# A change to a kernel

A Trainium2 kernel in raw Bass. Each change is traced through the code before it is run; then its result is given, and at the end why.

## The inputs

From the reference program:

~~~python
kernel_name = 'mk_xattn_seq_d2_seqx_r4_65af5c'
~~~

The reference program's inputs, by name, type and shape:

~~~text
x: float32 [4, 1024, 256]
ctx_1024: float32 [4, 154, 256]
L0_xattn_Wq1: float32 [256, 256]
L0_xattn_Wkv1: float32 [256, 512]
L0_xattn_Wo1: float32 [256, 256]
L0_xattn_bo1: float32 [256]
L0_xattn_Wq2: float32 [256, 256]
L0_xattn_Wkv2: float32 [256, 512]
L0_xattn_Wo2: float32 [256, 256]
L0_xattn_bo2: float32 [256]
L0_xattn_Wff1: float32 [256, 2048]
L0_xattn_bff1: float32 [2048]
L0_xattn_Wff2: float32 [1024, 256]
L0_xattn_bff2: float32 [256]
L0_xattn_ln1_s: float32 [256]
L0_xattn_ln1_b: float32 [256]
L0_xattn_ln2_s: float32 [256]
L0_xattn_ln2_b: float32 [256]
L0_xattn_ln3_s: float32 [256]
L0_xattn_ln3_b: float32 [256]
L1_xattn_Wq: float32 [256, 256]
L1_xattn_bq: float32 [256]
L1_xattn_Wk: float32 [256, 256]
L1_xattn_bk: float32 [256]
L1_xattn_Wv: float32 [256, 256]
L1_xattn_bv: float32 [256]
~~~

## The kernel

This version passes the check below. Parts that the changes do not touch are left out, as marked.

~~~python
from contextlib import ExitStack
import concourse.bass as bass
from concourse import mybir
F32 = mybir.dt.float32
BF16 = mybir.dt.bfloat16
ALU = mybir.AluOpType
ACT = mybir.ActivationFunctionType
AX_X = mybir.AxisListType.X
P = 128
B, S, D = 4, 1024, 256
H, DH = 16, 16
KD = D // P
CTX = 154
CT = CTX // 2
NCT = B * 2
CH = 256
TT = CH // P
NCH = B * S // CH
G = 4
W = P // G
NG = B * H // G
QH, QW = 2, 512
KT = S // P
STEPS = QH * KT
SLOTS = 2 * STEPS
NQ = S // P
PAIRS = G * NQ
# ... lines 28 to 32 left out
PART_AT = ((0, 1, 2), (2, 1, 0))
STACK = ((0, 1, 0), (1, 2, 2))
ROWS = 6 * DH
SHIFT = 2
# ... lines 37 to 43 stand in the diff
def stages(n):
    return (n < NCH,) + tuple(0 <= n - lag < NCH for lag in (MAX_LAG, ATT_LAG, MID_LAG, CROSS_LAG, LAST_LAG))
ON = 1
SEGMENTS = [(0, 4), (4, 6), (6, 8), (8, 10), (10, 12), (12, 16), (16, 20), (20, 22), (22, 24), (24, 26), (26, 27)]
def share(total, slot, at):
    if slot < at[0] or total == 0:
        return 0
    return 1 + min(total - 1, max(0, -(-(total - 1) * (slot + 1 - at[1]) // (at[2] - at[1]))))
def max_tiles(at):
    place = at + 1 - SUB * MAX_FROM
    early, late = SUB * (MAX_MID - MAX_FROM), SUB * (MAX_END - MAX_MID)
# ... lines 55 to 57 left out
def xattn_kernel(nc, t, out):
    ctx = ExitStack()
    with ctx:
# ... lines 61 to 66 left out
        parts_s = nc.dram_tensor("parts_s", (2, B * P * 3, KD, S), BF16).ap()
        v_s = nc.dram_tensor("v_s", (B * S, H * W), F32).ap()
        o1_s = nc.dram_tensor("o1_s", (B * H * W, S), F32).ap()
        q2_s = nc.dram_tensor("q2_s", (NCH * P * 3, KD, CH), BF16).ap()
        o2_s = nc.dram_tensor("o2_s", (NCH * H * W, CH), F32).ap()
        k2_s = nc.dram_tensor("k2_s", (P * 3, B, KD * CTX), BF16).ap()
        v2_s = nc.dram_tensor("v2_s", (B * CTX, H * W), F32).ap()
        kp_s = nc.dram_tensor("kp_s", (D, B * CTX), F32).ap()
        vp_s = nc.dram_tensor("vp_s", (B * CTX, D), F32).ap()
# ... lines 76 to 79 left out
        wo1 = sb("wo1", [P, KD, D])
        wq2 = sb("wq2", [P, KD, D])
# ... lines 82 to 99 left out
        vg = [sb(f"vg{u}", [P, KT, G * W]) for u in range(2)]
# ... lines 101 to 117 left out
        oT = sb("oT", [P, KD, CH])
# ... lines 119 to 127 left out
        q2st_full = sb("q2st", [P, H, CH], BF16)
        q2st = q2st_full[0:ROWS + SHIFT, :, :]
        k2st = sb("k2st", [ROWS + SHIFT, H, CTX], BF16)
        v2 = sb("v2", [CT, 2, H * W])
        kpT = sb("kpT", [P, KD, CTX])
        vp = sb("vp", [CT, 2, D])
        mx2 = sb("mx2", [P, H, TT])
        sh2_hi = sb("sh2_hi", [H * TT, P], BF16)
        sh2_lo = sb("sh2_lo", [H * TT, P], BF16)
# ... lines 137 to 146 left out
        den_c = [sb(f"den_c{i}", [P, H * CH // P]) for i in range(2)]
        p3 = th[:, :, 0:CTX]
        p3T = gb[0:CT, :, :]
        oT_rows, den_rows, oT2_rows = [x[:, :, :].rearrange("p k s -> p (k s)").rearrange(
            "p (i d) -> p i d", i=TT) for x in (oT, den, oT2)]
# ... lines 152 to 157 left out
        ctxT = [hT[:, 4:8, :].rearrange("p a q -> p (a q)")[:, 0:B * CTX],
                q2_parts[:, :, :].rearrange("p t n -> p (t n)").bitcast(F32)[:, 0:B * CTX]]
        kp_all = probs2_full[:, 4:8, :].rearrange("p a q -> p (a q)")[:, 0:KD * B * CTX].rearrange(
            "p (k n) -> p k n", k=KD)
        k2_part = [q2st_full[:, :, :].rearrange("p h s -> p (h s)")[:, i * KD * B * CTX:(i + 1) * KD * B * CTX].rearrange(
            "p (b k n) -> p b k n", b=B, k=KD) for i in range(3)]
        k2_rest = o_sb[:, :, 0:B * CTX // 2].rearrange("p f (b n) -> p f b n", n=CTX)
        ps_max = [ps(f"ps_max{i}", [P, 512]) for i in range(2)]
        ps_s = [ps(f"ps_s{i}", [P, 512]) for i in range(2)]
        ps_o = ps("ps_o", [P, 512])
# ... lines 168 to 173 stand in the diff
        s_load = sem("setup_pre_loaded")
        s_load2 = sem("setup_rest_loaded")
        s_const = sem("setup_constants")
        s_ct = sem("setup_ctx_turned")
# ... lines 178 to 200 left out
        def loop_sem(name):
            loop_sems.append(sem(name))
            return loop_sems[-1]
# ... lines 204 to 215 left out
        a_mid = [loop_sem("pre_q_mid"), loop_sem("pre_k_mid")]
        a_lo = [loop_sem("pre_q_lo"), loop_sem("pre_k_lo")]
        a_v = loop_sem("pre_v")
        a_vc = loop_sem("pre_v_copied")
# ... lines 220 to 225 stand in the diff
        g_mT = loop_sem("att_max_turned")
        g_shi = loop_sem("att_shift_hi")
        g_slo = loop_sem("att_shift_lo")
# ... lines 229 to 241 left out
        c_on = [loop_sem(f"post_o_normed{i}") for i in range(2)]
        c_wo = [loop_sem(f"post_wo{i}") for i in range(2)]
# ... lines 244 to 248 left out
        c_xn = [loop_sem(f"post_normalised{i}") for i in range(2)]
        c_T = [loop_sem(f"post_turned{i}") for i in range(3)]
        c_y = [loop_sem(f"post_y{i}") for i in range(3)]
        c_q2 = loop_sem("post_q2")
        c_q2f = loop_sem("mid_q2_copied")
# ... lines 254 to 260 left out
        c_mx = loop_sem("post_max")
# ... lines 262 to 289 left out
        Q2F = 6
        def q2_heads(f):
            h0 = 3 * (f % Q2F)
            return f // Q2F, h0, min(3, H - h0)
        def within(v, hi):
            return v if isinstance(v, int) else nc.s_assert_within(
                v, 0, hi, skip_runtime_bounds_check_because="the loops' bounds are fixed by the shapes")
# ... lines 297 to 304 left out
                        body(pair * 2 + u, u, stages(n0 + u), stages(n0 + u - 1)[2], stages(n0 + u + 1))
        def walk(n, flags, pre, mid, cross, last, att_work, max_work, tail, loads=lambda slot: None,
                 late_last=False):
# ... lines 308 to 314 stand in the diff
                    yield from pre(n)
                yield from work
            chains = [
                (last(n - LAST_LAG) if has_last else iter(()), LAST_STEPS * has_last, LAST_AT),
                (cross(n - CROSS_LAG) if has_cross else iter(()), CROSS_STEPS * has_cross, CROSS_AT),
                (pre_mid(), PRE_STEPS * has_pre + MID_STEPS * has_mid, PRE_AT),
            ]
            def advance(i, slot, place=0, places=1):
                work, total, at = chains[i]
                at = [x * places for x in at]
                now = slot * places + place
                for _ in range(share(total, now - 1, at), share(total, now, at)):
                    next(work)
            for slot in range(SLOTS):
                for place in range(SUB):
                    if has_max:
                        max_work(SUB * slot + place)
                    if place == 0 and has_att:
                        att_work(slot)
                    if place == 1 and not late_last:
                        advance(0, slot)
                    if place == 2:
                        advance(2, slot)
                        if late_last:
                            advance(0, slot)
                        loads(slot)
                    advance(1, slot, place, SUB)
            tail()
            assert all(next(work, None) is None for work, _, _ in chains)
        block = ctx.enter_context(nc.Block())
        @block.sync
        def _(sp):
# ... lines 347 to 356 left out
            at = 0
            for name in VECTORS:
                rows = t[name].shape[0] // P
                sp.dma_start(cols_n[at:at + rows, :], t[name].rearrange("(k p) -> k p", p=P)).then_inc(s_load, 16)
                at += rows
            for dst, name in ((wq1, "Wq1"), (wkv1, "Wkv1")):
                sp.dma_start(dst[:, :, :], wt(t["L0_xattn_" + name])).then_inc(s_load, 16)
            loads = [
# ... lines 365 to 368 left out
                (wo1[:, :, :], wt(t["L0_xattn_Wo1"])), (wq2[:, :, :], wt(t["L0_xattn_Wq2"])),
# ... lines 370 to 375 left out
            for dst, src in loads:
                sp.dma_start(dst, src).then_inc(s_load2, 16)
# ... lines 378 to 391 left out
            def wait(of, count):
                sp.wait_ge(of, count)
                sp.sem_inc(p_sp, 1)
            def pre(p):
                for _ in range(4):
                    yield
                wait(a_T, ON + p + 1)
                load_x((p + 1) % NCH)
                for _ in range(3):
                    yield
                b, c = within(p // (S // CH), B - 1), p % (S // CH)
                for kind in range(2):
                    wait(a_lo[kind], ON + p + 1)
                    sp.dma_start(parts_s[kind].rearrange("(b p t) k (c s) -> b c p (t k) s", b=B, p=P, s=CH)[b, c],
                                 qk_parts[kind][:, :, :].rearrange("p t (k s) -> p (t k) s", k=KD)).then_inc(a_qkst, 16)
                wait(a_vc, ON + p + 1)
                sp.dma_start(v_s.rearrange("(c i p) n -> c p i n", i=TT, p=P)[p],
                             v_sb[:, :, :, :].rearrange("p i h w -> p i (h w)")).then_inc(a_vst, 16)
                yield
# ... lines 411 to 419 stand in the diff
                        "(b a j x) k s -> b a k x j s", b=B, a=2, j=G)[b, a, k]).then_inc(g_stack, 16)
                    for i, part in enumerate(STACK[kind]):
# ... lines 422 to 431 stand in the diff
            def load_den(which, rows):
                dram, tile = packed(which, rows)
                sp.dma_start(tile, dram).then_inc(c_den[which], 16)
# ... lines 435 to 445 left out
            def mid(o, has_pre):
                b, c = within(o // (S // CH), B - 1), o % (S // CH)
                wait(c_q2, ON + o)
                wait(c_x[0], ON + o)
                sp.dma_start(x0[:, :, :], t["x"].rearrange("b s d -> (b s) d").rearrange(
                    "(c i p) d -> c p i d", i=TT, p=P)[o]).then_inc(c_x0, 16)
                for i in range(QH):
                    wait(g_ost[i], ON + (o // (S // CH) + 1) * (H // G) * 16)
                rows = o1_s.rearrange("(b r) (c s) -> b c r s", b=B, s=CH)[b, c]
                load_den(0, rows)
                load_sums(oT, rows, c_in)
                yield
                wait(c_rd[0], ON + o + 1)
                store_inv(0, rows)
                yield
                wait(c_inv[0], ON + (o + 1) * 16)
                load_inv(den, rows, c_in)
                for _ in range(MID_STEPS - 3):
                    yield
                wait(c_q2lo, ON + o + 1)
                sp.dma_start(q2_s.rearrange("(o p t) k s -> o p (t k s)", p=P, t=3)[o],
                             q2_parts[:, :, :].rearrange("p t n -> p (t n)")).then_inc(c_q2st, 16)
                yield
            def load_cross(o):
                b = within(o // (S // CH), B - 1)
                wait(c_s, ON + o * H)
                wait(c_q2st, ON + (o + 1) * 16)
                q2, k2 = [x.rearrange("x (e k) s -> x e (k s)", k=KD) for x in (q2st, k2st[:, :, :])]
                sp.dma_start(q2[0:3 * DH, :, :], q2_s.rearrange("(o e x) k s -> o x e (k s)", o=NCH, e=H // KD)[o]
                             ).then_inc(c_q2stack, 16)
                sp.dma_start(k2[0:3 * DH, :, :], k2_s.rearrange("(e x) b n -> b x e n", e=H // KD)[b]
                             ).then_inc(c_kv, 16)
                for i in range(3):
# ... lines 479 to 482 left out
                    sp.dma_start(k2[rows, :, :], k2_s.rearrange(
                        "(e d t) b n -> b t d e n", e=H // KD, t=3)[b, STACK[1][i]]).then_inc(c_kv, 16)
                wait(c_av, ON + o * 4)
                sp.dma_start(v2[:, :, :], v2_s.rearrange("(b a p) n -> b p a n", b=B, p=CT)[b]).then_inc(c_kv, 16)
            def cross(o):
                for _ in range(14):
                    yield
                wait(c_slo, ON + o + 1)
                for row_, part in ((ROWS, sh2_hi), (ROWS + 1, sh2_lo)):
                    sp.dma_start(q2st[row_:row_ + 1, :, :].rearrange("a h (i p) -> a (h i) p", i=TT),
                                 part[:, :]).then_inc(c_shl, 16)
                for _ in range(11):
                    yield
                store_o2(o, 0)
                for _ in range(10):
# ... lines 498 to 500 left out
            def store_o2(o, e):
                wait(c_o, ON + o * 4 + 2 * e + 2)
# ... lines 503 to 506 left out
            def load_last_den(o):
                wait(c_ost, ON + (o + 1) * 32)
                load_den(1, o2_rows(o))
            def store_last_inv(o):
                wait(c_rd[1], ON + o + 1)
                store_inv(1, o2_rows(o))
            def load_last(o):
                wait(c_s3, ON + o)
                load_sums(oT2, o2_rows(o), c_o2)
                sp.dma_start(kpT[:, :, :], kp_s.rearrange("(k p) (b n) -> b p k n", p=P, b=B)[
                    within(o // (S // CH), B - 1)]).then_inc(c_o2, 16)
            def load_last_inv(o):
                wait(c_qp, ON + o)
                wait(c_inv[1], ON + (o + 1) * 16)
                load_inv(den2, o2_rows(o), c_o2)
                wait(c_av3, ON + o)
                sp.dma_start(vp[:, :, :], vp_s.rearrange("(b a p) n -> b p a n", b=B, p=CT)[
                    within(o // (S // CH), B - 1)]).then_inc(c_o2, 16)
            def last(o):
                for _ in range(LAST_STEPS - 1):
                    yield
                wait(c_out, ON + (o + 1) * 2)
# ... lines 529 to 531 left out
            def body(n, u, flags, att_before, after):
                has_max, has_att = flags[1:3]
                grp, m = n - ATT_LAG, n - MAX_LAG
                def store_o(group, qh):
# ... lines 536 to 547 stand in the diff
                                         part[:, :]).then_inc(g_shl, 16)
                def att_work(slot):
# ... lines 550 to 555 stand in the diff
                        for at, step in ((DEN_LOAD, load_last_den), (DEN_INV, store_last_inv),
                                         (LAST_LOAD, load_last), (SLOTS - 1, load_last_inv)):
                            if slot == at:
# ... lines 559 to 564 stand in the diff
        @block.gpsimd
        def _(pool):
            nc.gpsimd.memset(ident[:, :], 0.0).then_inc(s_const, 1)
            pool.wait_ge(s_const, 1)
# ... lines 569 to 575 left out
            def context():
# ... lines 577 to 582 left out
                for f in range(4):
                    k, bs = f // 2, slice((f % 2) * B // 2, (f % 2 + 1) * B // 2)
# ... lines 585 to 595 left out
            def parts(x, part, at, copied, hi_ready, rest_ready, mid_ready, lo_ready, count):
                hi, mid, lo = [part[:, i, :] for i in at]
# ... lines 598 to 602 left out
                nc.gpsimd.tensor_copy(mid, x[:, :]).then_inc(mid_ready, 1)
                pool.wait_ge(mid_ready, ON + count)
                nc.gpsimd.tensor_tensor(lo, x[:, :], mid, ALU.subtract).then_inc(lo_ready, 1)
            def pre(p):
                yield
                rstd(pre_mv, pre_ve, pre_rs, a_mv, a_ve, a_rs, p + 1)
                for _ in range(3):
# ... lines 610 to 616 left out
            def add_bias(dst, x, bias, done):
                for i in range(TT):
                    last = nc.gpsimd.tensor_tensor(dst[:, i, :], x[:, i, :], bias[:, :], ALU.add)
                last.then_inc(done, 1)
            def mid(o, has_pre):
                yield
                pool.wait_ge(c_x0, ON + (o + 1) * 16)
                add_bias(x0, x0, bo1, c_xb[0])
                for _ in range(3):
                    yield
                rstd(mv[0], ve[0], rs[0], c_mv[0], c_ve[0], c_rs[0], o + 1)
                for _ in range(3):
                    yield
                pool.wait_ge(c_q2st, ON + o * 16)
                parts(q2_f, q2_parts, PART_AT[0], c_q2f, c_q2hi, c_q2rest, c_q2mid, c_q2lo, o + 1)
                yield
                yield
# ... lines 634 to 636 left out
            def last_by(u):
                def last(o):
                    pool.wait_ge(c_outst, ON + o * 16)
                    add_bias(xb, x1[u], bo2, c_xb[1])
                    for _ in range(4):
                        yield
                    rstd(mv[1], ve[1], rs[1], c_mv[1], c_ve[1], c_rs[1], o + 1)
                    yield
                    pool.wait_ge(c_x[1], ON + o + 1)
                    add_bias(xb, x2, bff2, c_xb[2])
                    for _ in range(LAST_STEPS - 5):
                        yield
                return last
# ... lines 650 to 656 left out
        def _(act):
# ... lines 658 to 690 left out
            def pre(p):
# ... lines 692 to 696 left out
                for i in range(2):
# ... lines 698 to 700 left out
                    nc.scalar.copy(qk_parts[i][:, PART_AT[i][0], :], ps_pre[:, :]).then_inc(a_hi[i], 1)
                    nc.scalar.copy(qk_f[i][:, :], ps_pre[:, :]).then_inc(a_f[i], 1)
                    yield
                act.wait_ge(a_vst, ON + p * 16)
                act.wait_ge(a_v, ON + p + 1)
                nc.scalar.copy(v_sb[:, :, :, 0:DH].rearrange("p i h d -> p (i h) d"),
                               ps_pre[:, :].rearrange("p (n d) -> p n d", d=DH)).then_inc(a_vc, 1)
                yield
                yield
            def mid(o, has_pre):
                for _ in range(6):
                    yield
                act.wait_ge(c_T[0], ON + o + 1)
                affine(oT, ps_pre, 1, c_y[0])
                yield
                act.wait_ge(c_q2, ON + o + 1)
                act.wait_ge(c_q2lo, ON + o)
                act.wait_ge(c_q2st, ON + o * 16)
                nc.scalar.copy(q2_parts[:, PART_AT[0][0], :], ps_pre[:, :]).then_inc(c_q2hi, 1)
                nc.scalar.copy(q2_f[:, :], ps_pre[:, :]).then_inc(c_q2f, 1)
                yield
                yield
            def cross_by(spare):
                def cross(o):
                    for _ in range(16):
                        yield
                    for h in range(H):
                        act.wait_ge(c_s, ON + o * H + h + 1)
                        act.wait_ge(c_av, ON + o * 4 + max(0, h // G - 1))
                        nc.scalar.activation(probs2[:, h % 8, :], cross_banks[spare][h % 2][0:CT, :], ACT.Exp,
                                             scale=SCALE).then_inc(c_e, 1)
                        yield
                        if h % G == 0 and h or h == H - 1:
                            g = max(0, h - 1) // G
                            if g == 0:
                                act.wait_ge(c_ost, ON + o * 32)
                            act.wait_ge(c_av, ON + o * 4 + g + 1)
                            nc.scalar.copy(o2_sb[:, g // 2, (g % 2) * CH:(g % 2 + 1) * CH],
                                           ps_cross[:, 0:CH]).then_inc(c_o, 1)
                            yield
                return cross
            def last_by(spare):
                def last(o):
                    for _ in range(6):
                        yield
                    act.wait_ge(c_T[1], ON + o + 1)
                    affine(den2, ps_last, 2, c_y[1])
                    yield
                    for m in range(FM):
                        bank = last_banks[spare][m % 2]
                        act.wait_ge(c_f1, ON + o * FM + m + 1)
                        act.wait_ge(c_h, ON + o * FM + max(0, m - 1))
                        nc.scalar.activation(th[:, m % 2, :], bank[:, CH:2 * CH], ACT.Tanh, scale=GELU_A / 2,
                                             bias=b_tanh[:, m:m + 1]).then_inc(c_th, 1)
                        nc.scalar.activation(gb[:, m % 2, :], bank[:, CH:2 * CH], ACT.Identity, scale=0.5,
                                             bias=b_half[:, m:m + 1]).then_inc(c_gb, 1)
                        yield
                    for _ in range(5):
                        yield
                    act.wait_ge(c_T[2], ON + o + 1)
                    nc.scalar.copy(den2[:, :, :].rearrange("p k s -> p (k s)"), ps_last[:, :]).then_inc(c_y[2], 1)
                    yield
                    act.wait_ge(c_qp, ON + o + 1)
                    for k in range(KD):
                        nc.scalar.activation(oT2[:, k, :], ps_last[:, k * CH:(k + 1) * CH], ACT.Identity,
                                             bias=bql[:, k:k + 1]).then_inc(c_qpb, 1)
                    yield
                    yield
                    act.wait_ge(c_nm3, ON + o + 1)
                    for i in range(TT):
                        nc.scalar.activation(p3[:, i, :], ps_last[:, i * CH:i * CH + CTX], ACT.Exp,
                                             bias=nm3[:, i:i + 1], accum_out=sum3[:, i:i + 1]).then_inc(c_e3, 1)
                    yield
                    act.wait_ge(c_pT, ON + o + 1)
                    nc.scalar.copy(p3T[:, :, :].rearrange("p a s -> p (a s)"), ps_last[0:CT, :]).then_inc(c_pTc, 1)
                    yield
                    yield
                    yield
                return last
            def body(n, u, flags, att_before, after):
                grp = n - ATT_LAG
                def exp_tile(c, j):
                    act.wait_ge(g_s, ON + grp * 64 + c * G + j + 1)
                    act.wait_ge(g_av, ON + grp * STEPS + max(0, c - 1))
                    nc.scalar.activation(probs[:, c % 2, j, :], ps_s[j % 2][:, :], ACT.Exp, scale=SCALE).then_inc(g_e, 1)
                def o_copy(qh):
                    act.wait_ge(g_av, ON + grp * STEPS + (qh + 1) * KT)
                    act.wait_ge(g_ost[qh], ON + grp * 16)
                    nc.scalar.copy(o_sb[:, qh, :], ps_o[:, :]).then_inc(g_o, 1)
                def att_work(slot):
# ... lines 791 to 795 left out
                def tail():
# ... lines 797 to 803 left out
        def _(dve):
            for tile in (kst[0], kst[1], k2st):
                nc.vector.memset(tile[ROWS:ROWS + SHIFT, :, :], 1.0).then_inc(s_ones, 1)
            def context():
# ... lines 808 to 810 left out
                for f in range(4):
# ... lines 812 to 815 left out
                    nc.vector.tensor_tensor(k2_rest[:, f % 2, :, :], ps_s[f % 2][:, 0:half].rearrange(
                        "p (b n) -> p b n", n=CTX), k2_part[0][:, bs, k, :], ALU.subtract).then_inc(s_k2rest, 1)
# ... lines 818 to 832 left out
            def pre(p):
# ... lines 834 to 839 left out
                for _ in range(6):
# ... lines 841 to 844 left out
            def norm_o(which, sums, invs):
                o_flat = sums[:, :, :].rearrange("p k s -> p (k s)")
                nc.vector.tensor_tensor(o_flat, o_flat, invs[:, :, :].rearrange("p k s -> p (k s)"),
                                        ALU.mult).then_inc(c_on[which], 1)
# ... lines 849 to 853 left out
            def mid_by(u, has_last):
                def mid(o, has_pre):
                    yield
                    invert(0, o)
                    yield
                    yield
                    dve.wait_ge(c_in, ON + (o + 1) * 64)
                    norm_o(0, oT, den)
                    yield
                    dve.wait_ge(c_wo[0], ON + o + 1)
                    if has_last:
                        dve.wait_ge(c_xb[1], ON + o - LAST_LAG + MID_LAG + 1)
                    residual(0, x1[u], ps_pre, x0, o)
                    stats(x1[u], st[0], mv[0], c_st[0], c_mv[0], o * 2)
                    yield
                    dve.wait_ge(c_rs[0], ON + o + 1)
                    normalise(den_rows, x1[u], mv[0], rs[0], c_xn[0])
                    for _ in range(4):
                        yield
                return mid
            def cross_by(spare):
                def cross(o):
                    yield
# ... lines 877 to 883 stand in the diff
                    negative(ps_cross[0:H * TT, 0:P], sh2_hi, sh2_lo, c_shi, c_slo, o + 1)
                    for _ in range(CROSS_STEPS - 13):
                        yield
                return cross
            def last_by(spare):
                def last(o):
# ... lines 890 to 895 left out
                    dve.wait_ge(c_wo[1], ON + o + 1)
# ... lines 897 to 900 left out
                    normalise(oT2_rows, x2, mv[1], rs[1], c_xn[1])
                    yield
                    yield
                    for m in range(FM):
# ... lines 905 to 909 left out
                        nc.vector.scalar_tensor_tensor(hT[:, m, :], last_banks[spare][m % 2][:, 0:CH], bff1[:, m:m + 1],
                                                       th[:, m % 2, :], ALU.add, ALU.mult).then_inc(c_h, 1)
                        yield
                    for _ in range(4):
# ... lines 914 to 920 left out
                    nc.vector.tensor_reduce(mx3[:, :], ps_last[:, :].rearrange("p (i n) -> p i n", i=TT)[:, :, 0:CTX],
# ... lines 922 to 937 left out
            def negative(src, hi, lo, hi_done, lo_done, count):
                nc.vector.tensor_scalar(hi[:, :], src, -1.0, None, ALU.mult).then_inc(hi_done, 1)
                dve.wait_ge(hi_done, ON + count)
                nc.vector.scalar_tensor_tensor(lo[:, :], src, -1.0, hi[:, :], ALU.mult, ALU.subtract).then_inc(lo_done, 1)
            def body(n, u, flags, att_before, after):
                m = n - MAX_LAG
                def max_work(at):
                    for i in range(max_tiles(at - 1), max_tiles(at)):
                        dve.wait_ge(g_mt, ON + m * 2 * PAIRS + i + 1)
                        nc.vector.tensor_reduce(mxh[:, i // 2, i % 2:i % 2 + 1], ps_max[i % 2][:, :], AX_X,
                                                ALU.max).then_inc(g_mx, 1)
# ... lines 949 to 955 stand in the diff
                def inverses(slot):
                    if after[5] and slot == DEN_INV:
                        invert(1, n + 1 - LAST_LAG)
                walk(n, flags, pre, mid_by(1 - u, flags[5]), cross_by(not flags[2]), last_by(not flags[2]),
                     lambda slot: None, max_work, lambda: None, inverses, late_last=True)
# ... lines 961 to 964 left out
        def _(pe):
            mm = nc.tensor.matmul
# ... lines 967 to 971 left out
            def context():
# ... lines 973 to 988 left out
                half = B * CTX // 2
                for f in range(4):
# ... lines 991 to 993 left out
                    for k in range(KD):
                        last = mm(ps_s[f % 2][:, 0:half], wkv2[:, k, m * P:(m + 1) * P], ctxT[k][:, span],
# ... lines 996 to 999 left out
                    for k in range(KD):
                        last = mm(ps_w[f % 2][:, 0:half], wlT[:, 1, k, m * P:(m + 1) * P], ctxT[k][:, span],
# ... lines 1002 to 1004 left out
                for c in range(NCT):
                    if c >= 3:
                        pe.wait_ge(s_vpb, c - 2)
                    for k in range(KD):
                        mm(ps_w[c % 3][0:CT, 0:D], ctxT[k][:, c * CT:(c + 1) * CT], wkv2[:, k, D:2 * D],
                           start=(k == 0), stop=(k == KD - 1))
                    for k in range(KD):
                        last = mm(ps_w[c % 3][0:CT, D:2 * D], ctxT[k][:, c * CT:(c + 1) * CT], wlT[:, 2, k, :],
# ... lines 1013 to 1016 left out
            def turn(bank, x):
                for k in range(KD):
                    for i in range(TT):
                        last = nc.tensor.transpose(bank[:, k * CH + i * P:k * CH + (i + 1) * P],
                                                   x[:, i, k * P:(k + 1) * P], ident[:, :])
                return last
            def project(bank, w, y):
                for m in range(KD):
                    for k in range(KD):
                        last = mm(bank[:, m * CH:(m + 1) * CH], w[:, k, m * P:(m + 1) * P], y[:, k, :],
                                  start=(k == 0), stop=(k == KD - 1))
                return last
            def project_rows(bank, y, w):
                for i in range(TT):
                    for k in range(KD):
# ... lines 1032 to 1044 stand in the diff
                    pe.wait_ge(a_y, ON + (p + 1) * 2)
                    project(ps_pre, wq1, pre_yT).then_inc(a_p[0], 1)
                    yield
                    pe.wait_ge(a_f[0], ON + p + 1)
                    project(ps_pre, wkv1, pre_yT).then_inc(a_p[1], 1)
                    yield
                    pe.wait_ge(a_f[1], ON + p + 1)
                    project_rows(ps_pre, pre_yT, wkv1[:, :, D:2 * D]).then_inc(a_v, 1)
# ... lines 1053 to 1076 stand in the diff
                    for f in range(2 * Q2F):
                        if f == 0:
                            pe.wait_ge(c_q2stack, ON + (o + 1) * 64)
# ... lines 1080 to 1089 stand in the diff
                    pe.wait_ge(c_mx, ON + (o + 1) * 2 * Q2F)
                    nc.tensor.transpose(ps_cross[0:H * TT, 0:P], mx2[:, :, :].rearrange("p h i -> p (h i)"),
                                        ident[:, :]).then_inc(c_mT, 1)
                    for _ in range(3):
                        yield
                    for h in range(H):
                        if h == 0:
                            pe.wait_ge(c_shl, ON + (o + 1) * 32)
                        elif h % G == 1 and h > 1 and not spare:
                            pe.wait_ge(c_o, ON + o * 4 + h // G)
                        else:
                            pe.wait_ge(c_e, ON + o * H + h - spare)
                        at = h % (H // KD) * KD + h // (H // KD)
                        for a in range(2):
                            last = mm(cross_banks[spare][h % 2][0:CT, a * CH:(a + 1) * CH], k2st[:, at, a * CT:(a + 1) * CT],
                                      q2st[:, at, :], start=True, stop=True)
                        last.then_inc(c_s, 1)
                        yield
                        if h % G == 0 and h or h == H - 1:
                            g = max(0, h - 1) // G
                            pe.wait_ge(c_e, ON + o * H + h + 1)
                            if spare:
                                pe.wait_ge(c_o, ON + o * 4 + g)
                            for a in range(2):
                                for j in range(G):
                                    i = G * g + j
                                    last = mm(ps_cross[j * W:(j + 1) * W, 0:CH],
# ... lines 1117 to 1121 left out
            def last_by(spare):
                def last(o):
                    for _ in range(3):
                        yield
                    pe.wait_ge(c_on[1], ON + o + 1)
                    pe.wait_ge(c_out, ON + o * 2)
                    project_rows(ps_last, oT2, wo2).then_inc(c_wo[1], 1)
# ... lines 1129 to 1131 left out
                    pe.wait_ge(c_xn[1], ON + (o + 1) * 2)
                    turn(ps_last, oT2_rows).then_inc(c_T[1], 1)
                    yield
                    pe.wait_ge(c_y[1], ON + (o + 1) * 2)
                    for m in range(FM):
                        if m > spare:
                            pe.wait_ge(c_h, ON + o * FM + m - spare)
                        for part in range(2):
                            for k in range(KD):
                                last = mm(last_banks[spare][m % 2][:, part * CH:(part + 1) * CH],
# ... lines 1142 to 1146 left out
                    for q in range(4):
                        i = q // 2
                        for m in range((q % 2) * FM // 2, (q % 2 + 1) * FM // 2):
                            last = mm(ps_last[:, i * D:(i + 1) * D], hT[:, m, i * P:(i + 1) * P], wff2[:, m, :],
# ... lines 1151 to 1156 left out
                    turn(ps_last, x2).then_inc(c_T[2], 1)
                    yield
                    pe.wait_ge(c_y[2], ON + o + 1)
                    project(ps_last, wlT[:, 0, :, :], den2).then_inc(c_qp, 1)
                    yield
                    pe.wait_ge(c_qpb, ON + (o + 1) * 2)
                    for i in range(TT):
                        for k in range(KD):
                            last = mm(ps_last[:, i * CH:i * CH + CTX], oT2[:, k, i * P:(i + 1) * P], kpT[:, k, :],
# ... lines 1166 to 1177 left out
                    for i in range(TT):
                        for a in range(2):
                            last = mm(ps_last[:, i * D:(i + 1) * D], p3T[:, a, i * P:(i + 1) * P], vp[:, a, :],
# ... lines 1181 to 1185 left out
            def body(n, u, flags, att_before, after):
                grp, m = n - ATT_LAG, n - MAX_LAG
                def max_work(at):
                    qs, ks = qst[u], kst[u]
# ... lines 1190 to 1201 stand in the diff
                    qh, kt = divmod(c, KT)
                    if c == 0 and j == 0:
                        pe.wait_ge(g_shl, ON + (grp + 1) * 32)
                    pe.wait_ge(g_e, ON + grp * 64 + max(0, c * G + j - 1))
                    mm(ps_s[j % 2][:, :], kst[1 - u][:, j, kt * P:(kt + 1) * P],
                       qst[1 - u][:, j, qh * QW:(qh + 1) * QW], start=True, stop=True).then_inc(g_s, 1)
# ... lines 1208 to 1213 stand in the diff
                        last = mm(ps_o[j * W:(j + 1) * W, :], vg[1 - u][:, kt, j * W:(j + 1) * W],
                                  probs[:, c % 2, j, :], start=(kt == 0), stop=(kt == KT - 1),
                                  tile_position=(0, j * W))
                    last.then_inc(g_av, 1)
                def att_work(slot):
                    c, pair = divmod(slot, 2)
                    scores(c, 2 * pair)
                    scores(c, 2 * pair + 1)
                    if pair == 0 and c > 0:
                        values(c - 1)
# ... lines 1224 to 1230 stand in the diff
VECTORS = ["L0_xattn_bff1"] + [f"L0_xattn_ln{i + 1}_{c}" for c in "sb" for i in range(3)] + [
    "L1_xattn_bq", "L1_xattn_bk"]
N_FIRST = len(VECTORS) + 2
# ... lines 1234 to 1238 left out
def kernel(**inputs):
# ... lines 1240 to 1250 left out
    out = nc.dram_tensor("out_dram", (B, S, D), _mybir.dt.from_np(_np.dtype("float32")), kind="ExternalOutput").ap()
# ... lines 1252 to 1254 left out
~~~

## The check

Each version is built for the chip and then run in the instruction-level simulator with its race detector on. The run must end, and the outputs must be finite and agree with the reference within bounds. A version can fail by a data race, a semaphore race, a deadlock, NaN or inf, wrong values, a read of memory that it has not written, or a refusal by the build. The simulator fills memory that was never written with NaN and refuses most reads of bytes that still belong to an earlier tile.

## Change 1, to the kernel above

~~~diff
--- before.py
+++ after.py
@@ -37,7 +37,7 @@
 MAX_LAG, ATT_LAG, MID_LAG, CROSS_LAG, LAST_LAG = 4, 5, 9, 10, 11
 PRE_STEPS, MID_STEPS, CROSS_STEPS, LAST_STEPS = 8, 9, 36, 27
 PRE_AT, CROSS_AT, LAST_AT = (1, 5, 22), (0, 0, 24), (1, 1, 32)
-CROSS_LOAD, DEN_LOAD, DEN_INV, LAST_LOAD = 26, 25, 27, 29
+CROSS_LOAD, DEN_LOAD, DEN_INV, LAST_LOAD, V_LOAD = 26, 25, 27, 29, 8
 SUB = 3
 MAX_FROM, MAX_MID, MAX_END, MAX_TURN = 4, 14, 29, 29
 MAX_EARLY = 21
@@ -168,6 +168,7 @@
         ps_last = ps("ps_last", [P, 512])
         ps_cross = ps("ps_cross", [P, 512])
         ps_pre = ps("ps_pre", [P, 512])
+        cross_max_banks = ([ps_cross, ps_pre], ps_s)
         cross_banks = ([ps_cross, ps_cross], ps_s)
         last_banks = ([ps_last, ps_last], [ps_last, ps_max[0]])
         ps_w = [ps_last, ps_cross, ps_max[0]]
@@ -220,6 +221,7 @@
         a_qkst = loop_sem("pre_parts_stored")
         a_vst = loop_sem("pre_v_stored")
         g_stack = loop_sem("att_stacks_loaded")
+        g_v = loop_sem("att_values_loaded")
         g_mt = loop_sem("att_max_tile")
         g_mx = loop_sem("att_max")
         g_mp = loop_sem("att_max_of_pairs")
@@ -308,7 +310,7 @@
             has_pre, has_max, has_att, has_mid, has_cross, has_last = flags
             def pre_mid():
                 work = mid(n - MID_LAG, has_pre) if has_mid else iter(())
-                for _ in range(2 * has_mid):
+                for _ in range(3 * has_mid):
                     next(work)
                     yield
                 if has_pre:
@@ -411,9 +413,7 @@
             def load_stacks(m, par):
                 b, k, a = within(m // G, B - 1), (m % G) // 2, m % 2
                 wait(a_qkst, ON + (b + 1) * (S // CH) * 32)
-                wait(a_vst, ON + (b + 1) * (S // CH) * 16)
-                later = not isinstance(m, int) or m >= 2
-                if later:
+                if not isinstance(m, int) or m >= 2:
                     wait(g_s, ON + (m - 1) * 64)
                 for kind, stack in ((0, qst), (1, kst)):
                     sp.dma_start(stack[par][0:3 * DH, :, :], parts_s[kind].rearrange(
@@ -422,10 +422,12 @@
                         sp.dma_start(stack[par][(3 + i) * DH:(4 + i) * DH, :, :], parts_s[kind].rearrange(
                             "(b a j d t) k s -> b a k t d j s", b=B, a=2, j=G, t=3)[b, a, k, part]
                                      ).then_inc(g_stack, 16)
-                if later:
+            def load_values(m, par):
+                wait(a_vst, ON + (m // G + 1) * (S // CH) * 16)
+                if not isinstance(m, int) or m >= 2:
                     wait(g_av, ON + (m - 1) * STEPS)
-                src = v_s.rearrange("(b k p) (g n) -> b g p k n", b=B, p=P, g=H // G)
-                sp.dma_start(vg[par][:, :, :], src[b, m % G]).then_inc(g_stack, 16)
+                sp.dma_start(vg[par][:, :, :], v_s.rearrange("(b k p) (g n) -> b g p k n", b=B, p=P, g=H // G)[
+                    within(m // G, B - 1), m % G]).then_inc(g_v, 16)
             def packed(which, rows):
                 return (rows.rearrange("(r w) (c s) -> r c w s", w=W, c=P // H)[:, :, DH, :],
                         den_c[which][:, :])
@@ -536,12 +538,12 @@
                     wait(g_o, ON + group * QH + qh + 1)
                     sp.dma_start(o1_s.rearrange("(m p) (q s) -> m q p s", p=P, q=QH)[group, qh],
                                  o_sb[:, qh, :]).then_inc(g_ost[qh], 16)
-                if has_max:
+                if has_max and not (isinstance(n, int) and n < ATT_LAG + 1):
                     load_stacks(m, u)
                 if att_before:
                     store_o(grp - 1, 1)
                 def max_work(at):
-                    if at == SUB * MAX_TURN:
+                    if at == SUB * MAX_TURN + 1:
                         wait(g_slo, ON + m + 1)
                         for row_, part in ((ROWS, sh_hi), (ROWS + 1, sh_lo)):
                             sp.dma_start(qst[u][row_:row_ + 1, :, :].rearrange("a j (q p) -> a (j q) p", p=P),
@@ -550,6 +552,8 @@
                     if slot == SLOTS // 2 + 2:
                         store_o(grp, 0)
                 def loads(slot):
+                    if has_max and slot == V_LOAD:
+                        load_values(m, u)
                     if after[4] and slot == CROSS_LOAD:
                         load_cross(n + 1 - CROSS_LAG)
                     if after[5]:
@@ -559,6 +563,8 @@
                                 step(n + 1 - LAST_LAG)
                 walk(n, flags, pre, mid, cross, last, att_work, max_work, lambda: None, loads)
             run(sp, body, SEGMENTS[:1])
+            for m in range(2):
+                load_stacks(m, m)
             context()
             run(sp, body, SEGMENTS[1:])
             sp.wait_ge(c_outst, ON + NCH * 16)
@@ -877,7 +883,7 @@
                     for f in range(2 * Q2F):
                         i, h0, nh = q2_heads(f)
                         dve.wait_ge(c_mt, ON + o * 2 * Q2F + f + 1)
-                        nc.vector.tensor_reduce(mx2[:, h0:h0 + nh, i], cross_banks[spare][f % 2][:, 0:nh * CTX].rearrange(
+                        nc.vector.tensor_reduce(mx2[:, h0:h0 + nh, i], cross_max_banks[spare][f % 2][:, 0:nh * CTX].rearrange(
                             "p (h n) -> p h n", h=nh), AX_X, ALU.max).then_inc(c_mx, 1)
                         yield
                     dve.wait_ge(c_mT, ON + o + 1)
@@ -949,7 +955,7 @@
                     if at == SUB * MAX_TURN - 1:
                         dve.wait_ge(g_mx, ON + (m + 1) * 2 * PAIRS)
                         nc.vector.tensor_reduce(mxq[:, :], mxh[:, :, :], AX_X, ALU.max).then_inc(g_mp, 1)
-                    if at == SUB * MAX_TURN:
+                    if at == SUB * MAX_TURN + 1:
                         dve.wait_ge(g_mT, ON + m + 1)
                         dve.wait_ge(g_shl, ON + m * 32)
                         negative(ps_max[0][0:PAIRS, 0:P], sh_hi, sh_lo, g_shi, g_slo, m + 1)
@@ -1032,13 +1038,15 @@
                         last = mm(bank[:, i * D:(i + 1) * D], y[:, k, i * P:(i + 1) * P], w[:, k, :],
                                   start=(k == 0), stop=(k == KD - 1))
                 return last
-            def pre_by(has_mid):
+            def pre_by(has_mid, has_cross):
                 def pre(p):
                     for _ in range(3):
                         yield
                     pe.wait_ge(a_vc, ON + p)
                     if has_mid:
                         pe.wait_ge(c_q2f, ON + p - MID_LAG)
+                    if has_cross:
+                        pe.wait_ge(c_mx, ON + (p - CROSS_LAG + 1) * 2 * Q2F)
                     pe.wait_ge(a_xn, ON + (p + 1) * 2)
                     turn(ps_pre, pre_x).then_inc(a_T, 1)
                     yield
@@ -1053,24 +1061,28 @@
                     yield
                     yield
                 return pre
-            def mid(o, has_pre):
-                for _ in range(3):
-                    yield
-                if has_pre:
-                    pe.wait_ge(a_vc, ON + o + MID_LAG + 1)
-                pe.wait_ge(c_q2f, ON + o)
-                pe.wait_ge(c_on[0], ON + o + 1)
-                project_rows(ps_pre, oT, wo1).then_inc(c_wo[0], 1)
-                yield
-                yield
-                yield
-                pe.wait_ge(c_xn[0], ON + (o + 1) * 2)
-                turn(ps_pre, den_rows).then_inc(c_T[0], 1)
-                yield
-                pe.wait_ge(c_y[0], ON + (o + 1) * 2)
-                project(ps_pre, wq2, oT).then_inc(c_q2, 1)
-                yield
-                yield
+            def mid_by(takes_bank):
+                def mid(o, has_pre):
+                    for _ in range(3):
+                        yield
+                    if has_pre:
+                        pe.wait_ge(a_vc, ON + o + MID_LAG + 1)
+                    elif takes_bank:
+                        pe.wait_ge(c_mx, ON + (o - CROSS_LAG + MID_LAG + 1) * 2 * Q2F)
+                    pe.wait_ge(c_q2f, ON + o)
+                    pe.wait_ge(c_on[0], ON + o + 1)
+                    project_rows(ps_pre, oT, wo1).then_inc(c_wo[0], 1)
+                    yield
+                    yield
+                    yield
+                    pe.wait_ge(c_xn[0], ON + (o + 1) * 2)
+                    turn(ps_pre, den_rows).then_inc(c_T[0], 1)
+                    yield
+                    pe.wait_ge(c_y[0], ON + (o + 1) * 2)
+                    project(ps_pre, wq2, oT).then_inc(c_q2, 1)
+                    yield
+                    yield
+                return mid
             def cross_by(spare):
                 def cross(o):
                     yield
@@ -1080,10 +1092,10 @@
                             pe.wait_ge(c_kv, ON + (o + 1) * 80)
                             pe.wait_ge(c_o, ON + o * 4)
                         else:
-                            pe.wait_ge(c_mx, ON + o * 2 * Q2F + f - spare)
+                            pe.wait_ge(c_mx, ON + o * 2 * Q2F + f - 1)
                         i, h0, nh = q2_heads(f)
                         for j in range(nh):
-                            last = mm(cross_banks[spare][f % 2][:, j * CTX:(j + 1) * CTX], q2st[0:ROWS, h0 + j, i * P:(i + 1) * P],
+                            last = mm(cross_max_banks[spare][f % 2][:, j * CTX:(j + 1) * CTX], q2st[0:ROWS, h0 + j, i * P:(i + 1) * P],
                                       k2st[0:ROWS, h0 + j, :], start=True, stop=True)
                         last.then_inc(c_mt, 1)
                         yield
@@ -1190,12 +1202,12 @@
                     for i in range(max_tiles(at - 1), max_tiles(at)):
                         j, q, k = i // 2 // NQ, i // 2 % NQ, i % 2
                         if i == 0:
-                            pe.wait_ge(g_stack, ON + (m + 1) * 9 * 16)
+                            pe.wait_ge(g_stack, ON + (m + 1) * 6 * 16)
                             pe.wait_ge(g_slo, ON + m)
                         pe.wait_ge(g_mx, ON + m * 2 * PAIRS + max(0, i - 1))
                         mm(ps_max[i % 2][:, :], qs[0:ROWS, j, q * P:(q + 1) * P],
                            ks[0:ROWS, j, k * 512:(k + 1) * 512], start=True, stop=True).then_inc(g_mt, 1)
-                    if at == SUB * MAX_TURN:
+                    if at == SUB * MAX_TURN + 1:
                         pe.wait_ge(g_mp, ON + m + 1)
                         nc.tensor.transpose(ps_max[0][0:PAIRS, 0:P], mxq[:, :], ident[:, :]).then_inc(g_mT, 1)
                 def scores(c, j):
@@ -1208,6 +1220,8 @@
                 def values(c):
                     qh, kt = divmod(c, KT)
                     pe.wait_ge(g_e, ON + grp * 64 + (c + 1) * G)
+                    if c == 0:
+                        pe.wait_ge(g_v, ON + (grp + 1) * 16)
                     if kt == 0:
                         pe.wait_ge(g_o, ON + grp * QH + qh)
                     for j in range(G):
@@ -1224,7 +1238,7 @@
                 def tail():
                     if flags[2]:
                         values(STEPS - 1)
-                walk(n, flags, pre_by(flags[3]), mid, cross_by(not flags[2]), last_by(not flags[2]), att_work, max_work, tail)
+                walk(n, flags, pre_by(flags[3], flags[4]), mid_by(flags[4] and flags[2]), cross_by(not flags[2]), last_by(not flags[2]), att_work, max_work, tail)
             run(pe, body, SEGMENTS[:1])
             context()
             run(pe, body, SEGMENTS[1:])
~~~

### Trace

1. The diff, in order:
- `V_LOAD = 8`: a slot number.
- `cross_max_banks = ([ps_cross, ps_pre], ps_s)`: bank choice.
- `g_v`: new loop semaphore.
- `pre_mid` takes three mid steps before pre, formerly two.
- `load_stacks` loses the value load and its `a_vst` and `g_av` waits; `load_values` writes `vg[par]` and increments `g_v`.
- Stacks are skipped for integer n below 6; both pairs (`qst`, `kst`) load before `context()`.
- The turn of the maxima moves from sub-slot 87 to 88 (`sh_hi`, `sh_lo`, `ps_max[0]`).
- SP calls `load_values` at slot 8.
- DVE and PE cross maxima use the new banks; the PE wait becomes `f - 1`.
- PE pre and mid gain waits on `c_mx` before writing `ps_pre`.
- PE waits `g_stack` at `(m + 1) * 6 * 16`, formerly 9, and `g_v` at c == 0.

2. Is `vg` reloaded too early? The load waits `g_av >= ON + (m-1)*STEPS`, STEPS = 16. For m = 2 that is ON+16, so group 0, the previous reader of `vg[0]`, is complete. For m = 15 it is ON+224, covering groups 0 to 13. For m = 0 and 1 there is no earlier reader. The source waits `a_vst` at ON+64 for m = 0..3, four chunks of 16. Batch 0 is finished by pre(3) in body 3, before body 4. These waits order the load.

3. Is `vg` read too early? Group m is consumed in body m+5, and `values(0)` waits `g_v` at ON+(grp+1)*16. One DMA per group increments it: ON+16 for group 0, ON+256 for group 15. At slot 8 of body m+4 the load is issued, and that of group m+1 waits for `g_av` through group m-1. Could group m+1's completion fill group m's wait? Body m+4 on SP later passes `wait(g_slo, ...)` only for maxima, so this alone does not order the value DMA. However, in body m+5 SP reaches `store_o(grp, 0)` only at slot 18, after slot 8. Thus two value DMAs may be outstanding if the first is very slow. This is a possible weakness, but the stack count below occurs earlier.

4. Does the shared `ps_pre` collide with the last mid reader? Cross(o), f = 1, writes `ps_pre` after f = 0 waited `c_q2stack` at ON+(o+1)*64. That load follows `c_q2st`, whose store waits `c_q2lo`; the low part derives from `q2_f` and the bank copies. The previous body's projection is therefore drained. This closes on that chain.

5. Does bank alternation hold? f = 2 reuses `ps_cross` and waits ON+o*12+1, the maximum of f = 0. f = 11 reuses `ps_pre` from f = 9 and waits ON+o*12+10, which includes maximum 9. Each output has at most 3*154 = 462 fp32 columns, within 512. The DVE reads the same named bank. Under spare the former subtraction of True was already 1.

6. Can the new `c_mx` wait deadlock PE? CROSS_AT over 36 steps, scaled by three, gives `1 + ceil(35*(now+1)/72)`. The thirteenth advance, f = 11, comes at now = 22, slot 7. The pre turn is advance 7 of 17, from three mid steps, three pre yields, then the turn; `1 + ceil(16*(slot-4)/17) >= 7` first at slot 10. Without pre, mid's projection is advance 4 of 9, at slot 9. Both follow all twelve maxima in PE program order. The counts ON+(p-9)*12 and ON+(o)*12 name the current cross chunk. No cycle is found.

7. Does the third early mid step change pairing? SP step 2 waits `c_rd[0]`, signalled by DVE `invert` in step 2. SP step 3 then loads `den`. PE's first three steps are bare yields, ACT's six also, and DVE step 3 is bare. The producers are still issued before their consumers.

8. Does moving the turn to 88 break it? DVE's `mxq` reduction stays at 86, PE transposes at 88 after `g_mp`, DVE splits at 88 after `g_mT`, and SP waits `g_slo` at 88. SUB*32 = 96, so 88 is reached. The three engines agree.

9. How many increments does one stack load make? For each kind of `((0, qst), (1, kst))` there is one DMA to rows 0:48, then `for i, part in enumerate(STACK[kind])` issues three to rows 48 to 95. `STACK` has three entries for each kind. That is 2*(1+3) = 8 DMAs, or 128. The former ninth was the value load, agreeing with 9*16. The analogous `c_q2stack` wait is 64 for 1+3.

10. What does PE now ask? For m = 0: ON+96 while the loads supply 128. The waits are ON+96, ON+192, ON+288, ON+384 for m = 0, 1, 2, 3; earlier groups alone supply 0, 128, 256, 384. At m = 3 the wait is satisfied entirely by m = 0..2, and at m = 15 it asks 1536 against 1920 already supplied earlier. PE then reads `qs[0:ROWS]` and `ks[0:ROWS]`, all 96 rows, with nothing covering the missing DMAs.

11. Does another line close m = 0? SP issues `load_stacks(0, 0)` and `load_stacks(1, 1)` consecutively before `context()`. For m < 2 there is no `g_s` wait, so sixteen DMAs may be outstanding, 256 increments on one semaphore. The Trainium skill's DMA page says completion is not FIFO per issuing engine, and warns that two in-flight DMAs sharing a semaphore can fill each other's count. Thus ON+96 can be met by various subsets, including increments from `qst[1]` and `kst[1]`. The printed `g_slo` wait starts at ON+0 for m = 0 and adds nothing. Hidden context lines show no printed wait on `g_stack`.

12. The forecast: the first fault met is PE's `g_stack` wait for m = 0, an ambiguous wait on mixed DMA increments, before its matmul makes the consequent unordered read of `kst`. The short 6 instead of 8 makes a data-race report the close alternative. Bank sharing and step order hold; the semaphore defect should be reported first.

Verdict before the run: it fails with a semaphore race (chance of passing: 4 in 100).

### Result

The version failed with a semaphore race.

~~~text
SemaphoreRace: PE (I-12375) waits for semaphore $150 att_stacks_loaded >= 97, which can be met by SP (I-263) (incremented it to 17), SP (I-264) (incremented it to 33), SP (I-265) (incremented it to 49), SP (I-266) (incremented it to 65), SP (I-267) (incremented it to 81), SP (I-268) (incremented it to 97) and also by SP (I-275) (incremented it to 177), SP (I-276) (incremented it to 193), SP (I-277) (incremented it to 209), SP (I-278) (incremented it to 225), SP (I-279) (incremented it to 241), SP (I-280) (incremented it to 257): on hardware the wait may pass after either.
~~~

## Trying a fix

Steps 9 to 11 found it. On `att_stacks_loaded`, values 17 to 97 are six of group 0's eight DMAs; 177 to 257 are group 1's. The count must become eight, with group 1 held until ON+128. Step 3's `g_v` overlap gets ordering too.

~~~diff
--- before.py
+++ after.py
@@ -427,4 +427,5 @@
                 if not isinstance(m, int) or m >= 2:
                     wait(g_av, ON + (m - 1) * STEPS)
+                wait(g_v, ON + m * 16)
                 sp.dma_start(vg[par][:, :, :], v_s.rearrange("(b k p) (g n) -> b g p k n", b=B, p=P, g=H // G)[
                     within(m // G, B - 1), m % G]).then_inc(g_v, 16)
@@ -565,4 +566,5 @@
             run(sp, body, SEGMENTS[:1])
             for m in range(2):
+                wait(g_stack, ON + m * 8 * 16)
                 load_stacks(m, m)
             context()
@@ -1203,5 +1205,5 @@
                         j, q, k = i // 2 // NQ, i // 2 % NQ, i % 2
                         if i == 0:
-                            pe.wait_ge(g_stack, ON + (m + 1) * 6 * 16)
+                            pe.wait_ge(g_stack, ON + (m + 1) * 8 * 16)
                             pe.wait_ge(g_slo, ON + m)
                         pe.wait_ge(g_mx, ON + m * 2 * PAIRS + max(0, i - 1))
~~~

Group 1's stack increments now follow all eight that PE's wait at 129 counts; later stack loads follow `g_slo`, hence PE's preceding wait. Each value load likewise follows the previous one's completion. The added SP waits need only DMAs already issued, so they bring no cycle. The extra `p_sp` increments from `wait` and hidden aliases of `qst` or `kst` before `context()` are the remaining risk, judged modest. Chance of passing: 83 in 100.

The patched version passed the check.

The pass confirms the repaired `g_stack` protocol in the simulator; the patched version was not run on a chip. The fault is cured with more order than needed: group 1's stack loads lose their overlap with group 0's, which two semaphores by parity would keep. The pass does not prove that `wait(g_v, ON + m * 16)` was needed.

## Why change 1 failed

The deciding rule is in the Trainium skill's DMA page: completion is not FIFO, and DMAs in flight on one semaphore can fill each other's count. Before the change, the m = 1 loads came a body later, after SP's `wait(g_slo, ON + m + 1)` for m = 0, which follows PE's `g_stack` wait. A count of 8 alone would still let group 1 fill group 0's count (not run). A chip could read unfilled stacks.

The trace in hindsight. The forecast before the run was right. Step 11 decided it, with the short count of steps 9 and 10. Step 11 leaned on left-out context lines for the absence of another `g_stack` wait; the message confirms the race. Step 3's open doubt about `g_v` was not reported by the failing run, which stopped at `g_stack`; the patched version adds a wait there, so its pass does not settle whether the doubt was a fault. The bank sharing and the moved turn stand in the patched version unreported.

To carry over. When a change issues loads for two buffers back to back that used to be a body apart, and a wait counts only the first's, check that each buffer's loads have their own semaphore, or that the second buffer's loads are ordered after the first's have completed or after the wait that counts the first's, and recount the DMAs per load against the wait's multiplier after one is moved away.
